# A change to a kernel

A Trainium2 kernel in Tile for eight cores. Each change is traced through the code before it is run; then its result is given, and at the end why.

## The inputs

From the reference program:

~~~python
kernel_name = 'mk_xattn_ffn_d1_seqx_r8_167d5c'
~~~

The reference program's inputs, by name, type and shape, before any split over the cores:

~~~text
x: bfloat16 [32, 128, 128]
ctx_1024: bfloat16 [32, 128, 128]
L0_xattn_Wq: bfloat16 [128, 128]
L0_xattn_bq: bfloat16 [128]
L0_xattn_Wk: bfloat16 [128, 128]
L0_xattn_bk: bfloat16 [128]
L0_xattn_Wv: bfloat16 [128, 128]
L0_xattn_bv: bfloat16 [128]
L0_xattn_Wo: bfloat16 [128, 128]
L0_xattn_bo: bfloat16 [128]
L0_ffn_w_g: bfloat16 [8, 128]
L0_ffn_c_fc: bfloat16 [8, 128, 512]
L0_ffn_c_proj: bfloat16 [8, 512, 128]
~~~

## The kernel

This version passes the check below.

~~~python
import concourse.bass as bass
import concourse.tile as tile
from concourse import mybir
from concourse.masks import make_identity, make_upper_triangular
F32 = mybir.dt.float32
I32 = mybir.dt.int32
BF = mybir.dt.bfloat16
H = mybir.dt.float16
ALU = mybir.AluOpType
ACTF = mybir.ActivationFunctionType
AX = mybir.AxisListType
ET = mybir.EngineType
NB = 4
E = 8
CAP = 1280.0
GROUPS = [list(range(8))]
RSQ8 = 8.0 ** -0.5
DEN_MAX = 1e30
NR = 8
ORDER = """
jk:3:1 jk:3:3 jk:3:2 st:0 jk:3:1 tc:0:0 jk:3:3 wkm tce:0:A pw:0 jk:3:1 st:1
km:0:1 km:1:2 kme:0:A ap:0 tc:1:3 pw:1 vm:0:0 kme:1:A tce:1:V tx:0:1 ones ve:0:A
km:2:3 txe:0:V upper woc jk:2:1 qm:0:2 vm:1:1 wgt:0 qe:0:A ltri wge boc
sx:0:0:0 sx:1:0:1 km:3:2 ap:1 jk:0:4 xb:0 R tx:1:0 ve:1:V sx:0:1:0 txe:1:V kme:2:V
qm:1:1 jk:0:5 xb:1 qe:1:V sx:1:1:1 kme:3:V jk:3:4 sx:2:0:0 sel av:0:0 jk:2:1 av:1:3
nr:0 sx:3:0:1 ct:0:1 nr:1 sx:2:1:0 jk:0:1 cte:0 ct:1:2 jk:0:4 cte:1 wo:0:0 sx:3:1:1
xe:0 jk:2:4 s2:0 t2:0:3 x1h:0 av:2:1 t2e:0:V jk:0:1 pw2:0 ur:2:A:0 nr:2 lgm:0:2
ct:2:0 ur:0:A:1 rt:0 av:3:3 cte:2 ur:1:A:0 nr:3 fl ct:3:1 ur:3:A:1 cte:3 sq:0:V
flm:2 wo:1:0 ur:4:A:0 fle xe:1 sq:2:V dw:0:3 IF:1 x1h:1 t2:1:2 s2:1 ur:5:A:1
t2e:1:V dw:2:0 pw2:1 sq:1:V lgm:1:2 ur:12:A:0 rt:1 dw:1 ur:10:A:1 sq:4:V d1 lr:1
sq:5:V cm:2 ur:6:A:0 cme sq:3:V dw:4:2 cc sq:10:P sq:12:V dw:3 ex ur:7:A:1
d2 go ur:8:A:0 gr dw:5 sq:6:P sp:0:V ai:0:1 ur:11:A:1 sp:2:V ac:0 dw:10:3
sq:8:V ac:2 sq:7:P sc:10 dw:6:2 ev:0 ur:13:A:0 sc:2 ur:14:A:1 sc:3 dw:8:1 sc:6
sq:11:P dw:7 sc:8 ur:15:A:0 sc:7 dw:12:0 sq:13:V ur:9:A:1 em:0 sc:12 dw:11 sq:15:P
sq:14:V dw:13 sc:11 dw:14:2 sq:9:V sc:13 dw:9 sc:14 dw:15 sc:9 sc:15 em:1
"""
def input_shard_spec():
    ax = ("core_a", "core_b", "hbm")
    return {"x": (ax, None, None), "ctx_1024": (ax, None, None)}
def kernel(tc, ins, outs):
    nc = tc.nc
    V, S, G, T = nc.vector, nc.scalar, nc.gpsimd, nc.tensor
    out = outs[0][:]
    ins = {k: v[:] for k, v in ins.items()}
    from contextlib import ExitStack
    with ExitStack() as es:
        es.enter_context(tc.manual_schedule(engines={ET.PE, ET.Activation, ET.DVE, ET.Pool}))
        cst = es.enter_context(tc.tile_pool(name="cst", bufs=1))
        wk = es.enter_context(tc.tile_pool(name="wk", bufs=2))
        ffp = es.enter_context(tc.tile_pool(name="ffp", bufs=3))
        ps = es.enter_context(tc.tile_pool(name="ps", bufs=1, space=bass.MemoryType.PSUM))
        def bank(k, dt=F32):
            return ps.tile([128, 512 if dt == F32 else 1024], dt, tag=f"b{k}", bufs=1, name=f"b{k}")
        def big(k):
            return ps.tile([128, 1024], F32, tag=f"big{k}", bufs=1, name=f"big{k}")
        def act_copy(o, i):
            S.activation(out=o, in_=i, func=ACTF.Copy)
        def dve_copy(o, i):
            V.tensor_copy(out=o, in_=i)
        copy = {"A": act_copy, "V": dve_copy}
        x = cst.tile([128, NB, 128], BF, name="x")
        ctx = cst.tile([128, NB, 128], BF, name="ctx")
        xr = ins["x"].rearrange("b s c -> (b s) c").rearrange("(h p i) c -> p h i c", h=2, i=2)
        cr = ins["ctx_1024"].rearrange("b p c -> p b c")
        wts, bia = {}, {}
        def ldw(n, eng):
            t = cst.tile([128, 128], BF, name="w" + n)
            eng.dma_start(out=t[:], in_=ins["L0_xattn_" + n])
            wts[n] = t
        def ldb(n, eng):
            t = cst.tile([128, 1], BF, name="b" + n)
            eng.dma_start(out=t[:], in_=ins["L0_xattn_" + n].rearrange("(p o) -> p o", o=1))
            bia[n] = t
        nc.sync.dma_start(out=x[:, 0:2, :], in_=xr[:, 0, :, :])
        nc.scalar.dma_start(out=ctx[:, 0:2, :], in_=cr[:, 0:2, :])
        ldw("Wk", nc.sync)
        ldw("Wq", nc.scalar)
        nc.sync.dma_start(out=x[:, 2:4, :], in_=xr[:, 1, :, :])
        nc.sync.dma_start(out=ctx[:, 2:4, :], in_=cr[:, 2:4, :])
        ldb("bq", nc.scalar)
        ldw("Wv", nc.sync)
        ldb("bv", nc.sync)
        ldw("Wo", nc.sync)
        bo = cst.tile([128, 128], BF, name="bo")
        nc.sync.dma_start(out=bo[:], in_=ins["L0_xattn_bo"].partition_broadcast(128))
        wg = cst.tile([8, 128], BF, name="wg")
        nc.sync.dma_start(out=wg[:], in_=ins["L0_ffn_w_g"])
        wfc = cst.tile([128, E, 512], BF, name="wfc")
        wpj = cst.tile([128, E, 4, 128], BF, name="wpj")
        for e0 in (0, 4):
            nc.sync.dma_start(out=wfc[:, e0:e0 + 4, :], in_=ins["L0_ffn_c_fc"][e0:e0 + 4].rearrange("e c f -> c e f"))
            nc.sync.dma_start(
                out=wpj[:, e0:e0 + 4, :, :],
                in_=ins["L0_ffn_c_proj"][e0:e0 + 4].rearrange("e (p j) c -> p e j c", j=4),
            )
        jkt = cst.tile([128, 512], BF, name="jkt")
        V.memset(jkt[:], 0.5)
        identb = cst.tile([128, 128], BF, name="identb")
        make_identity(nc, identb[:])
        mh = cst.tile([128, 2], F32, name="mh")
        half = cst.tile([16, 128], H, name="half")
        G.memset(mh[:], -0.5)
        G.memset(half[:], 0.5)
        cmask = cst.tile([128, 4, 4, 4, 8], BF, name="cmask")
        V.memset(cmask[:], 0.0)
        for m in range(4):
            V.memset(cmask[:, m, :, m, :], 1.0)
        ident = cst.tile([128, 128], H, name="ident")
        V.tensor_copy(out=ident[:], in_=identb[:])
        vaug = cst.tile([128, NB, 16, 9], BF, name="vaug")
        G.memset(vaug[:], 1.0)
        def flat(ap):
            return ap.rearrange("p b t -> p (b t)")
        hs = [slice(0, 2), slice(2, 4)]
        def persistent(name, shape, dt):
            return cst.tile([128] + shape, dt, name=name)
        ctxT = persistent("ctxT", [NB, 128], BF)
        xn = persistent("xn", [NB, 128], H)
        xnT = persistent("xnT", [NB, 128], H)
        Km = persistent("Km", [NB, 4, 128], H)
        QT = persistent("QT", [NB, 128], H)
        Wkm = persistent("Wkm", [4, 128], BF)
        xb = persistent("xb", [NB, 129], F32)
        xn2 = persistent("xn2", [NB, 129], H)
        y = persistent("y", [NB, 128], F32)
        x1h = persistent("x1h", [NB, 128], H)
        items = ORDER.split()
        SUMS = [[u for u in range(8 * h, 8 * h + 8) if f"sc:{u}" in items] for h in range(2)]
        woe = persistent("woe", [129], H)
        boe = persistent("boe", [129], F32)
        xn2T = persistent("xn2T", [NB, 128], H)
        lg = persistent("lg", [NB, E], F32)
        t8 = persistent("t8", [NB, E], F32)
        cT = persistent("cT", [2, 2, 2, 64], H)
        rs2 = persistent("rs2", [NB], F32)
        rs4 = persistent("rs4", [NB], F32)
        ria = persistent("ria", [NB, 16], F32)
        ones = persistent("ones", [128], H)
        ut = persistent("ut", [128], H)
        us = persistent("us", [128], H)
        sel = persistent("sel", [4, 128], H)
        R = persistent("R", [32], F32)
        wgT = persistent("wgT", [8], H)
        ltc = cst.tile([16, 8], H, name="ltc")
        lt = cst.tile([16, 128], H, name="lt")
        oh = persistent("oh", [NB, 2, E], H)
        w = persistent("w", [NB, E], F32)
        ohf = [oh[:, t].rearrange("p k e -> p (k e)") for t in range(NB)]
        ec = cst.tile([16, 16], H, name="ec")
        rk = persistent("rk", [NB, 16], F32)
        wo = persistent("wo", [NB, 2, E], F32)
        dd = persistent("dd", [NB], F32)
        ex = persistent("ex", [NB], F32)
        pp = persistent("pp", [NB, 2], F32)
        cnt = cst.tile([2, 16], H, name="cnt")
        every = [persistent(f"every{h}", [8, 256], BF) for h in range(2)]
        outv = out.rearrange("b s c -> (b s) c").rearrange("(r h p i) c -> h p r (i c)", r=8, h=2, i=2)
        t_ = {}
        def ln_stats(src, key):
            mv = cst.tile([128, 2, 2], F32, name=key + "mv")
            sts = []
            for i in range(2):
                st = cst.tile([128, 6], F32, name=f"{key}st{i}")
                V.bn_stats(out=st[:], in_=src[:, i, :])
                sts.append(st)
            for i in range(2):
                V.bn_aggr(out=mv[:, i, :], in_=sts[i][:])
            rs = cst.tile([128, 2], F32, name=key + "rs")
            V.tensor_scalar_add(out=rs[:], in0=mv[:, :, 1], scalar1=1e-5)
            t_[key] = (mv, rs)
        def ln_pow(key):
            G.tensor_tensor(out=t_[key][1][:], in0=t_[key][1][:], in1=mh[:], op=ALU.pow)
        def centre(src, dst):
            st = cst.tile([128, 6], F32, name=dst.name + "st")
            mv = cst.tile([128, 2], F32, name=dst.name + "mv")
            V.bn_stats(out=st[:], in_=src[:])
            V.bn_aggr(out=mv[:], in_=st[:])
            V.tensor_scalar(out=dst[:, 0:128], in0=src[:], scalar1=mv[:, 0:1], scalar2=None, op0=ALU.subtract)
            V.tensor_copy(out=dst[:, 128:129], in_=mv[:, 0:1])
        def xbias(h):
            mv = t_[f"L{h}"][0]
            xh = xb[:, hs[h], 0:128]
            G.tensor_tensor(out=xh, in0=x[:, hs[h], :], in1=mv[:, :, 0:1].to_broadcast([128, 2, 128]), op=ALU.subtract)
            G.tensor_tensor(out=xh, in0=xh, in1=boe[:, 0:128].unsqueeze(1).to_broadcast([128, 2, 128]), op=ALU.add)
            G.tensor_tensor(out=xb[:, hs[h], 128], in0=mv[:, :, 0], in1=boe[:, 128:129].to_broadcast([128, 2]), op=ALU.add)
        def ln2_stats(h):
            mv = cst.tile([128, 2, 2], F32, name=f"M{h}mv")
            for i in range(2):
                st = wk.tile([128, 6], F32, name=f"M{i}st")
                V.bn_stats(out=st[:], in_=xn2[:, 2 * h + i, 0:128])
                V.bn_aggr(out=mv[:, i, :], in_=st[:])
            t_[f"M{h}"] = mv
        def ln2_pow(h):
            G.tensor_scalar(out=rs2[:, hs[h]], in0=t_[f"M{h}"][:, :, 1], scalar1=1e-5, scalar2=None, op0=ALU.add)
            G.tensor_tensor(out=rs2[:, hs[h]], in0=rs2[:, hs[h]], in1=mh[:], op=ALU.pow)
            G.tensor_tensor(out=rs4[:, hs[h]], in0=rs2[:, hs[h]], in1=rs2[:, hs[h]], op=ALU.mult)
        def y_init(h):
            o = y if len(SUMS[h]) == 8 else x1h
            G.tensor_tensor(out=o[:, hs[h], :], in0=xn2[:, hs[h], 0:128], in1=xn2[:, hs[h], 128:129].to_broadcast([128, 2, 128]),
                            op=ALU.add)
        def ln_apply(src, dst, key):
            mv, rs = t_[key]
            for i in range(2):
                V.tensor_scalar(out=dst[:, i, :], in0=src[:, i, :], scalar1=mv[:, i, 0:1], scalar2=rs[:, i:i + 1],
                                op0=ALU.subtract, op1=ALU.mult)
        def transposes(key, k, src, dt):
            t_[key] = pt = bank(k, dt)
            for i in range(2):
                T.transpose(out=pt[:, i * 128:(i + 1) * 128], in_=src[:, i, :], identity=(identb if dt == BF else ident)[:])
        def wkm():
            V.tensor_tensor(out=Wkm[:], in0=wts["Wk"][:].unsqueeze(1).to_broadcast([128, 4, 128]),
                            in1=cmask[:].rearrange("p m j n d -> p m (j n d)"), op=ALU.mult)
        def km(b, k):
            t_[f"km{b}"] = pk = bank(k)
            for m in range(4):
                T.matmul(out=pk[:, m * 128:(m + 1) * 128], lhsT=Wkm[:, m, :], rhs=ctxT[:, b, :], start=True, stop=True)
        def qm(h, k):
            t_[f"qm{h}"] = pq = bank(k)
            T.matmul(out=pq[:, 0:256], lhsT=wts["Wq"][:], rhs=flat(xnT[:, hs[h], :]), start=True, stop=True)
        def qe(h, e):
            o = QT[:, hs[h], :].rearrange("p b (i q) -> p i b q", i=2)
            i = t_[f"qm{h}"][:, 0:256].rearrange("p (i b q) -> p i b q", i=2, b=2)
            if e == "A":
                S.activation(out=o, in_=i, func=ACTF.Identity, bias=bia["bq"][:])
            else:
                V.tensor_scalar(out=o, in0=i, scalar1=bia["bq"][:], scalar2=None, op0=ALU.add)
        def vm(h, k):
            t_[f"vm{h}"] = pv = bank(k)
            for i in range(2):
                T.matmul(out=pv[:, i * 128:(i + 1) * 128], lhsT=ctxT[:, 2 * h + i, :], rhs=wts["Wv"][:], start=True, stop=True)
        def ve(h, e):
            copy[e](vaug[:, hs[h], :, 0:8], t_[f"vm{h}"][:, 0:256].rearrange("p (b h d) -> p b h d", b=2, h=16))
        def sx(b, jp, k):
            if f"E{b}" not in t_:
                t_[f"E{b}"] = wk.tile([128, 16, 128], BF, name="Et", bufs=3)
            s = big(k)
            for m in range(4):
                for j in (2 * jp, 2 * jp + 1):
                    r = slice(32 * j, 32 * j + 32)
                    T.matmul(out=s[:, (j % 2) * 512 + m * 128:(j % 2) * 512 + m * 128 + 128], lhsT=Km[r, b, m, :],
                             rhs=QT[r, b, :], start=True, stop=True)
            S.activation(out=t_[f"E{b}"][:, 8 * jp:8 * jp + 8, :], in_=s[:].rearrange("p (h q) -> p h q", h=8),
                         func=ACTF.Exp, scale=RSQ8)
        def heads(a):
            return a[:, 0:144].rearrange("p (h d) -> p h d", h=16)
        def av(b, k):
            t_[f"av{b}"] = a = bank(k)
            for h in range(16):
                T.matmul(out=heads(a)[:, h, :], lhsT=t_[f"E{b}"][:, h, :], rhs=vaug[:, b, h, :], start=True, stop=True)
        def normalise(a, ri, cn):
            V.reciprocal(out=ri, in_=heads(a)[:, :, 8])
            V.tensor_tensor(out=cn.rearrange("p (h d) -> p h d", h=16), in0=heads(a)[:, :, 0:8],
                            in1=ri.unsqueeze(2).to_broadcast([128, 16, 8]), op=ALU.mult)
        def nr(b):
            t_[f"cn{b}"] = cn = wk.tile([128, 128], H, name="cn")
            normalise(t_[f"av{b}"], ria[:, b, :], cn[:])
        def ct(b, k):
            t_[f"ct{b}"] = p = bank(k, H)
            T.transpose(out=p[:, 0:128], in_=t_[f"cn{b}"][:], identity=ident[:])
        def cte(b):
            V.tensor_scalar(out=cT[:, b // 2, :, b % 2, :], in0=t_[f"ct{b}"][:, 0:128].rearrange("p (i q) -> p i q", i=2),
                            scalar1=bia["bv"][:], scalar2=None, op0=ALU.add)
        def wom(h, k):
            t_[f"wo{h}"] = po = bank(k)
            for i in range(2):
                T.matmul(out=po[:, i * 129:(i + 1) * 129], lhsT=cT[:, h, i].rearrange("p b q -> p (b q)"), rhs=woe[:],
                         start=True, stop=True)
        def xe(h):
            V.tensor_tensor(out=flat(xn2[:, hs[h], :]), in0=t_[f"wo{h}"][:, 0:258], in1=flat(xb[:, hs[h], :]), op=ALU.add)
        def lgm(h, k):
            t_[f"lg{h}"] = pl = bank(k)
            for i in range(2):
                T.matmul(out=pl[:, i * 8:i * 8 + 8], lhsT=xn2T[:, 2 * h + i, :], rhs=wgT[:], start=True, stop=True)
        def rt(h):
            bs = hs[h]
            lgv = t_[f"lg{h}"][:, 0:16].rearrange("p (i e) -> p i e", i=2)
            for i in range(2):
                V.max(out=t8[:, 2 * h + i, :], in_=lgv[:, i, :])
            V.tensor_tensor(out=oh[:, bs, 0, :], in0=lgv, in1=t8[:, bs, 0:1].to_broadcast([128, 2, E]), op=ALU.is_equal)
            ge = wk.tile([128, 2, E], H, name="ge")
            V.tensor_tensor(out=ge[:], in0=lgv, in1=t8[:, bs, 1:2].to_broadcast([128, 2, E]), op=ALU.is_ge)
            V.tensor_tensor(out=oh[:, bs, 1, :], in0=ge[:], in1=oh[:, bs, 0, :], op=ALU.subtract)
        def fl():
            cl = wk.tile([128, NB, 16], F32, name="cl")
            V.tensor_scalar(out=cl[:], in0=ria[:], scalar1=1e-30, scalar2=DEN_MAX, op0=ALU.max, op1=ALU.min)
            t_["fl"] = f = wk.tile([128, NB * 16], H, name="fl")
            V.tensor_tensor(out=f[:], in0=cl[:].rearrange("p b h -> p (b h)"), in1=ria[:].rearrange("p b h -> p (b h)"),
                            op=ALU.not_equal)
        def flm(k):
            t_["flp"] = pf = bank(k)
            T.matmul(out=pf[:, 0:64], lhsT=ones[:], rhs=t_["fl"][:], start=True, stop=True)
        def fle():
            t_["fi"] = fi = wk.tile([128, 1], I32, name="fi")
            V.tensor_reduce(out=fi[0:1, :], in_=t_["flp"][0:1, 0:64], axis=AX.X, op=ALU.max)
        def cm(k):
            t_["cm"] = pc = bank(k)
            for t in range(NB):
                T.matmul(out=pc[:, 0:16], lhsT=ones[:], rhs=ohf[t], start=(t == 0), stop=(t == NB - 1))
        def cme():
            V.tensor_copy(out=cnt[:], in_=t_["cm"][0:2, 0:16])
        def cc():
            with tc.collective(replica_groups=GROUPS, shared_outs=[ec[:]], sems=1) as c:
                (recv,) = c.sems
                inc = c.remote_dma_broadcast_einops(ec[:], cnt[:], remote_sem=recv, repeat="R p f -> S (R p) f")
                c.wait_inc(recv, inc, acquire=[ec[:]])
        def lr(k):
            t_["lr"] = pr = bank(k)
            for hb in range(2):
                for i in range(2):
                    o = pr[:, (2 * hb + i) * 16:(2 * hb + i) * 16 + 16]
                    mats = [(ones, t) for t in range(2 * hb)] + [(ut, 2 * hb), (ut if i else us, 2 * hb + 1)]
                    for n, (l, t) in enumerate(mats):
                        T.matmul(out=o, lhsT=l[:], rhs=ohf[t], start=(hb + i + n == 0), stop=False,
                                 skip_group_check=True)
        def go():
            pr = t_["lr"]
            T.matmul(out=pr[:, 0:64], lhsT=lt[:], rhs=ec[:].unsqueeze(1).to_broadcast([16, 4, 16]), start=False, stop=False,
                     skip_group_check=True)
            T.matmul(out=pr[:, 0:64].rearrange("p (t k e) -> p t k e", t=4, k=2)[:, :, 1, :], lhsT=half[:],
                     rhs=ec[:, 0:8].unsqueeze(1).to_broadcast([16, 4, 8]), start=False, stop=True, skip_group_check=True)
        def d1():
            G.tensor_tensor(out=dd[:], in0=t8[:, :, 1], in1=t8[:, :, 0], op=ALU.subtract)
            G.tensor_tensor(out=dd[:], in0=dd[:], in1=rs2[:], op=ALU.mult)
        def exq():
            S.activation(out=ex[:], in_=dd[:], func=ACTF.Exp)
        def d2():
            V.tensor_scalar(out=dd[:], in0=ex[:], scalar1=1.0, scalar2=None, op0=ALU.add)
            V.reciprocal(out=dd[:], in_=dd[:])
            V.tensor_tensor(out=pp[:, :, 0], in0=dd[:], in1=rs4[:], op=ALU.mult)
            V.tensor_tensor(out=pp[:, :, 1], in0=ex[:], in1=pp[:, :, 0], op=ALU.mult)
            V.tensor_tensor(out=wo[:], in0=oh[:], in1=pp[:].unsqueeze(3).to_broadcast([128, NB, 2, E]), op=ALU.mult)
        def gr():
            V.scalar_tensor_tensor(out=rk[:].rearrange("p b k -> p (b k)"), in0=t_["lr"][:, 0:64], scalar=CAP,
                                   in1=wo[:].rearrange("p b k e -> p (b k e)"), op0=ALU.is_le, op1=ALU.mult)
            V.tensor_tensor(out=w[:], in0=rk[:, :, 0:8], in1=rk[:, :, 8:16], op=ALU.add)
        A, rs_, yds = {}, {}, {}
        ups, sqs, dws, free = [], [], [], list(range(NR))
        left = [len(s) for s in SUMS]
        accs, sps = {}, {}
        lacc = [4 - len(s) // 2 for s in SUMS]
        mine = {}
        def ur(u, e, k):
            hb, x_ = divmod(u, 8)
            h = big(k)
            for j in range(4):
                T.matmul(out=h[:, j * 256:(j + 1) * 256], lhsT=wfc[:, x_, j::4], rhs=flat(xn2T[:, hs[hb], :]),
                         start=True, stop=True)
            ups.append(u)
            n = free.pop(0)
            rs_[u] = (n, ffp.tile([128, 1024], BF, name=f"r{n}", bufs=1))
            if e == "A":
                S.activation(out=rs_[u][1][:], in_=h[:], func=ACTF.Relu)
            else:
                V.tensor_scalar(out=rs_[u][1][:], in0=h[:], scalar1=0.0, scalar2=None, op0=ALU.max)
        def sq(u, e):
            A[u] = a = cst.tile([128, 4, 256], BF, name=f"A{u}")
            sqs.append(u)
            n, r = rs_[u]
            free.append(n)
            {"V": V, "P": G}[e].tensor_tensor(out=a[:].rearrange("p j t -> p (j t)"), in0=r[:], in1=r[:], op=ALU.mult)
        def down(u):
            for i in range(2):
                c0 = ((u % 2) * 2 + i) * 128
                for j in range(4):
                    T.matmul(out=yds[u // 2][:, c0:c0 + 128], lhsT=A[u][:, j, i * 128:(i + 1) * 128], rhs=wpj[:, u % 8, j, :],
                             start=(j == 0), stop=(j == 3))
        def dw(u, k=None):
            if u % 2 == 0:
                yds[u // 2] = bank(k)
            dws.append(u)
            down(u)
        def sc(u):
            hb, e = divmod(u, 8)
            left[hb] -= 1
            if not left[hb]:
                mine[hb] = cst.tile([128, 256], BF, name=f"mine{hb}")
            for i in range(2):
                t = 2 * hb + i
                c0 = ((u % 2) * 2 + i) * 128
                V.scalar_tensor_tensor(out=y[:, t, :] if left[hb] else mine[hb][:, i * 128:(i + 1) * 128],
                                       in0=yds[u // 2][:, c0:c0 + 128], scalar=w[:, t, e:e + 1], in1=y[:, t, :], op0=ALU.mult,
                                       op1=ALU.add)
        def sp(p, e):
            hb, q = divmod(p, 4)
            sps[p] = s = ffp.tile([128, 2, 2, 128], BF, name="sp", bufs=6)
            if e == "V":
                V.tensor_tensor(out=s[:], in0=yds[p][:].rearrange("p (e b c) -> p e b c", e=2, b=2),
                                in1=w[:, hs[hb], 2 * q:2 * q + 2].rearrange("p b e -> p e b").unsqueeze(3).to_broadcast([128, 2, 2, 128]),
                                op=ALU.mult)
            else:
                for z in range(2):
                    for i in range(2):
                        c0 = (z * 2 + i) * 128
                        S.activation(out=s[:, z, i, :], in_=yds[p][:, c0:c0 + 128], func=ACTF.Copy,
                                     scale=w[:, 2 * hb + i, 2 * q + z:2 * q + z + 1])
        def ai(hb, k):
            accs[hb] = acc = bank(k)
            T.matmul(out=acc[:, 0:256], lhsT=ident[:], rhs=flat(x1h[:, hs[hb], :]), start=True, stop=False, skip_group_check=True)
        def ac(p):
            lacc[p // 4] -= 1
            for z in range(2):
                T.matmul(out=accs[p // 4][:, 0:256], lhsT=identb[:], rhs=sps[p][:, z].rearrange("p b c -> p (b c)"),
                         start=False, stop=(lacc[p // 4] == 0 and z == 1), skip_group_check=True)
        def ev(hb):
            S.activation(out=flat(y[:, hs[hb], :]), in_=accs[hb][:, 0:256], func=ACTF.Copy)
        def em(hb):
            with tc.collective(replica_groups=GROUPS, shared_outs=[every[hb][:]], sems=1) as c:
                (recv,) = c.sems
                inc = c.remote_dma_broadcast_einops(every[hb][:], mine[hb][:], remote_sem=recv, repeat="R p f -> S p R f")
                c.wait_inc(recv, inc, acquire=[every[hb][:]])
            nc.sync.dma_start(out=outv[hb], in_=every[hb][:])
        def slow(k):
            Et = wk.tile([128, 16, 128], BF, name="EtS", bufs=1)
            NM = wk.tile([128, 4, 32], H, name="NM", bufs=1)
            mT = wk.tile([128, 128], H, name="mT", bufs=1)
            ri = wk.tile([128, 16], F32, name="riS", bufs=1)
            cn = wk.tile([128, 128], H, name="cnS", bufs=1)
            cTs = wk.tile([128, NB, 128], H, name="cTs", bufs=1)
            Qs = wk.tile([128, 128], H, name="Qs", bufs=1)
            Ks = wk.tile([128, 4, 128], H, name="Ks", bufs=1)
            Vs = wk.tile([128, 16, 9], BF, name="Vs", bufs=1)
            with tc.For_i(0, NB, 1) as b:
                one = bass.ds(b, 1)
                V.tensor_copy(out=Qs[:], in_=QT[:, one, :].rearrange("p o q -> p (o q)"))
                V.tensor_copy(out=Ks[:].rearrange("p m k -> p (m k)"), in_=Km[:, one, :, :].rearrange("p o m k -> p (o m k)"))
                V.tensor_copy(out=Vs[:].rearrange("p h d -> p (h d)"), in_=vaug[:, one, :, :].rearrange("p o h d -> p (o h d)"))
                V.memset(NM[:], 0.0)
                for j in range(4):
                    s = bank(k)
                    r = slice(32 * j, 32 * j + 32)
                    T.matmul(out=s[:], lhsT=Qs[r, :], rhs=Ks[r, :, :].rearrange("p m k -> p (m k)"), start=True, stop=True)
                    V.tensor_reduce(out=NM[:, j, 0:4], in_=s[:].rearrange("p (m k) -> p m k", m=4), axis=AX.X, op=ALU.max,
                                    negate=True)
                mt = bank(k, H)
                T.transpose(out=mt[:, 0:128], in_=NM[:].rearrange("p j m -> p (j m)"), identity=ident[:])
                V.tensor_copy(out=mT[:], in_=mt[:, 0:128])
                for j in range(4):
                    s = bank(k)
                    r = slice(32 * j, 32 * j + 32)
                    for m in range(4):
                        o = s[:, m * 128:m * 128 + 128]
                        T.matmul(out=o, lhsT=Ks[r, m, :], rhs=Qs[r, :], start=True, stop=False)
                        T.matmul(out=o, lhsT=sel[r, m, :], rhs=mT[r, :], start=False, stop=True)
                    S.activation(out=Et[:, 4 * j:4 * j + 4, :], in_=s[:].rearrange("p (h q) -> p h q", h=4), func=ACTF.Exp,
                                 scale=RSQ8)
                a = bank(k)
                for h in range(16):
                    T.matmul(out=heads(a)[:, h, :], lhsT=Et[:, h, :], rhs=Vs[:, h, :], start=True, stop=True)
                normalise(a, ri[:], cn[:])
                c = bank(k, H)
                T.transpose(out=c[:, 0:128], in_=cn[:], identity=ident[:])
                V.tensor_scalar(out=cTs[:, one, :].rearrange("p o q -> p (o q)"), in0=c[:, 0:128], scalar1=bia["bv"][:],
                                scalar2=None, op0=ALU.add)
            for h in range(2):
                V.tensor_copy(out=cT[:, h], in_=cTs[:, hs[h], :].rearrange("p b (i q) -> p i b q", i=2))
                wom(h, k)
                xe(h)
                if f"rt:{h}" not in done:
                    continue
                ln2_stats(h)
                ln2_pow(h)
                y_init(h)
                transposes("St", k, xn2[:, hs[h], 0:128], H)
                V.tensor_copy(out=flat(xn2T[:, hs[h], :]), in_=t_["St"][:, 0:256])
                lgm(h, k)
                rt(h)
            rS = wk.tile([128, 1024], BF, name="rS", bufs=1)
            for u in ups:
                hb, e = divmod(u, 8)
                r = rS if u in sqs else rs_[u][1]
                for j2 in range(2):
                    h = bank(k)
                    for j in range(2):
                        T.matmul(out=h[:, j * 256:(j + 1) * 256], lhsT=wfc[:, e, 2 * j2 + j::4], rhs=flat(xn2T[:, hs[hb], :]),
                                 start=True, stop=True)
                    S.activation(out=r[:, j2 * 512:(j2 + 1) * 512], in_=h[:], func=ACTF.Relu)
                if u in sqs:
                    V.tensor_tensor(out=A[u][:].rearrange("p j t -> p (j t)"), in0=r[:], in1=r[:], op=ALU.mult)
            for u in dws:
                down(u)
        def fallback(k):
            val = nc.values_load(t_["fi"][0:1, 0:1], engines=(ET.PE, ET.DVE, ET.Activation, ET.Pool, ET.SP), min_val=0, max_val=128,
                                 skip_runtime_bounds_check_because="a count of at most 128 partitions, only compared")
            with tc.If(val > 0):
                slow(k)
        def t2e(h, e):
            copy[e](flat(xn2T[:, hs[h], :]), t_[f"t2{h}"][:, 0:256])
        def upper():
            make_upper_triangular(nc, ut[:], val=1.0, diag=True)
            make_upper_triangular(nc, us[:], val=1.0, diag=False)
        def ltri():
            G.memset(ltc[:], 0.5)
            G.affine_select(out=ltc[:], in_=ltc[:], pattern=[[2, 8]], compare_op=ALU.is_gt, fill=0.0, base=0,
                            channel_multiplier=-1)
            pid = nc.gpsimd.partition_id()
            G.tensor_copy(out=lt[:], in_=ltc[:, bass.ds(pid, 1)].to_broadcast([16, 128]))
        def wgt(k):
            t_["wgt"] = p = bank(k, BF)
            T.transpose(out=p[:, 0:8], in_=wg[:], identity=identb[0:8, 0:8])
        def keep_warm(k, n):
            p = bank(k)
            for _ in range(n):
                T.matmul(out=p[:, 0:256], lhsT=jkt[:, 0:128], rhs=jkt[:, 0:256], start=True, stop=True)
        tasks = {
            "jk": keep_warm,
            "st": lambda h: ln_stats(x[:, hs[h], :], f"L{h}"),
            "pw": lambda h: ln_pow(f"L{h}"),
            "ap": lambda h: ln_apply(x[:, hs[h], :], xn[:, hs[h], :], f"L{h}"),
            "tc": lambda h, k: transposes(f"tc{h}", k, ctx[:, hs[h], :], BF),
            "tce": lambda h, e: copy[e](flat(ctxT[:, hs[h], :]), t_[f"tc{h}"][:, 0:256]),
            "wkm": wkm, "km": km,
            "kme": lambda b, e: copy[e](Km[:, b].rearrange("p m k -> p (m k)"), t_[f"km{b}"][:]),
            "tx": lambda h, k: transposes(f"tx{h}", k, xn[:, hs[h], :], H),
            "txe": lambda h, e: copy[e](flat(xnT[:, hs[h], :]), t_[f"tx{h}"][:, 0:256]),
            "qm": qm, "qe": qe, "vm": vm, "ve": ve, "sx": sx, "av": av, "nr": nr, "ct": ct, "cte": cte, "wo": wom, "xe": xe,
            "s2": ln2_stats, "pw2": ln2_pow,
            "x1h": y_init,
            "t2": lambda h, k: transposes(f"t2{h}", k, xn2[:, hs[h], 0:128], H),
            "t2e": t2e, "lgm": lgm, "rt": rt, "fl": fl, "flm": flm, "fle": fle, "IF": fallback,
            "cm": cm, "cme": cme, "cc": cc, "lr": lr, "go": go, "d1": d1, "ex": exq, "d2": d2, "gr": gr,
            "ur": ur, "sq": sq, "dw": dw, "sc": sc, "sp": sp, "ai": ai, "ac": ac, "ev": ev, "em": em,
            "xb": xbias, "woc": lambda: centre(wts["Wo"], woe), "boc": lambda: centre(bo, boe),
            "ones": lambda: G.memset(ones[:], 1.0),
            "upper": upper, "ltri": ltri,
            "R": lambda: V.tensor_reduce(out=R[:], in_=identb[:].rearrange("p (j m) -> p m j", j=4), axis=AX.X, op=ALU.add),
            "sel": lambda: G.tensor_copy(out=sel[:], in_=R[:, 0:4].unsqueeze(2).to_broadcast([128, 4, 128])),
            "wgt": wgt,
            "wge": lambda: V.tensor_copy(out=wgT[:], in_=t_["wgt"][:, 0:8]),
        }
        done = set()
        for item in items:
            done.add(item)
            name, *args = item.split(":")
            tasks[name](*[int(a) if a.isdigit() else a for a in args])
~~~

## The check

Each version is built for the chip and then run in the instruction-level simulator with its race detector on. The run must end, and the outputs must be finite and agree with the reference within bounds. A version can fail by a data race, a semaphore race, a deadlock, NaN or inf, wrong values, a read of memory that it has not written, or a refusal by the build. The simulator fills memory that was never written with NaN and refuses most reads of bytes that still belong to an earlier tile. Tile gives a tile its slot at its first write; tiles of one tag take their slots in the order in which the code first writes them, while other ready work may be reordered; a deadlock over slots is found when the kernel is built.

## Change 1, to the kernel above

~~~diff
--- before.py
+++ after.py
@@ -18,21 +18,22 @@
 DEN_MAX = 1e30
 NR = 8
 ORDER = """
-jk:3:1 jk:3:3 jk:3:2 st:0 jk:3:1 tc:0:0 jk:3:3 wkm tce:0:A pw:0 jk:3:1 st:1
-km:0:1 km:1:2 kme:0:A ap:0 tc:1:3 pw:1 vm:0:0 kme:1:A tce:1:V tx:0:1 ones ve:0:A
-km:2:3 txe:0:V upper woc jk:2:1 qm:0:2 vm:1:1 wgt:0 qe:0:A ltri wge boc
-sx:0:0:0 sx:1:0:1 km:3:2 ap:1 jk:0:4 xb:0 R tx:1:0 ve:1:V sx:0:1:0 txe:1:V kme:2:V
-qm:1:1 jk:0:5 xb:1 qe:1:V sx:1:1:1 kme:3:V jk:3:4 sx:2:0:0 sel av:0:0 jk:2:1 av:1:3
-nr:0 sx:3:0:1 ct:0:1 nr:1 sx:2:1:0 jk:0:1 cte:0 ct:1:2 jk:0:4 cte:1 wo:0:0 sx:3:1:1
-xe:0 jk:2:4 s2:0 t2:0:3 x1h:0 av:2:1 t2e:0:V jk:0:1 pw2:0 ur:2:A:0 nr:2 lgm:0:2
-ct:2:0 ur:0:A:1 rt:0 av:3:3 cte:2 ur:1:A:0 nr:3 fl ct:3:1 ur:3:A:1 cte:3 sq:0:V
-flm:2 wo:1:0 ur:4:A:0 fle xe:1 sq:2:V dw:0:3 IF:1 x1h:1 t2:1:2 s2:1 ur:5:A:1
-t2e:1:V dw:2:0 pw2:1 sq:1:V lgm:1:2 ur:12:A:0 rt:1 dw:1 ur:10:A:1 sq:4:V d1 lr:1
-sq:5:V cm:2 ur:6:A:0 cme sq:3:V dw:4:2 cc sq:10:P sq:12:V dw:3 ex ur:7:A:1
-d2 go ur:8:A:0 gr dw:5 sq:6:P sp:0:V ai:0:1 ur:11:A:1 sp:2:V ac:0 dw:10:3
-sq:8:V ac:2 sq:7:P sc:10 dw:6:2 ev:0 ur:13:A:0 sc:2 ur:14:A:1 sc:3 dw:8:1 sc:6
-sq:11:P dw:7 sc:8 ur:15:A:0 sc:7 dw:12:0 sq:13:V ur:9:A:1 em:0 sc:12 dw:11 sq:15:P
-sq:14:V dw:13 sc:11 dw:14:2 sq:9:V sc:13 dw:9 sc:14 dw:15 sc:9 sc:15 em:1
+jk:2 jk:4 jk:5 st:0 jk:2 tc:0:3 jk:4 pw:0 tce:0:V wkm jk:3 km:0:0
+ap:0 tc:1:3 st:1 tx:0:1 kme:0:A vm:0:2 jk:1 txe:0:A ve:0:V km:1:0 tce:1:A pw:1
+qm:0:1 woc vm:1:3 qe:0:A km:2:2 ones jk:1 upper kme:1:A boc sx:0:0:0 wgt:1
+sx:1:0:1 wge ltri ap:1 km:3:0 jk:1 R tx:1:1 ve:1:V jk:1 xb:1 sx:1:1:0
+txe:1:V jk:2 kme:2:V qm:1:3 jk:4 qe:1:V sx:0:1:1 jk:6 xb:0 kme:3:V sx:2:0:0 av:1:3
+jk:2 sel av:0:1 nr:1 sx:2:1:1 ct:1:2 nr:0 sx:3:0:0 jk:1 cte:1 ct:0:3 jk:3
+cte:0 wo:0:0 av:2:3 xe:0 sx:3:1:1 s2:0 t2:0:1 x1h:0 jk:3 t2e:0:V nr:2 pw2:0
+jk:1 lgm:0:2 ur:4:A:0 rt:0 ct:2:3 av:3:0 ur:0:A:1 cte:2 nr:3 fl ct:3:3 ur:1:A:0
+cte:3 sq:4:V flm:1 wo:1:2 ur:2:A:1 fle xe:1 dw:4:0 s2:1 x1h:1 t2:1:3 ur:3:A:0
+t2e:1:V pw2:1 sq:0:V lgm:1:1 ur:5:A:1 rt:1 dw:0:2 sq:2:P ur:6:A:0 sq:3:V IF:1 cm:3
+ur:7:A:1 cme lr:3 d1 ur:8:A:0 cc sq:5:V sq:1:P dw:2:1 dw:3 sq:7:V dw:5
+go ex ur:9:A:1 d2 sq:6:P dw:1 ur:10:A:0 gr sp:0:V ai:1:3 ur:11:A:1 sp:1:V
+ai:0:2 sq:8:P ac:0 sq:9:V ac:1 dw:6:1 dw:7 ev:0 sq:11:V ur:12:A:0 sc:4 sq:10:P
+dw:8:2 sc:5 dw:9 sc:6 ur:13:A:1 sc:7 ur:14:A:0 sq:12:P sp:4:V dw:10:0 dw:11 sq:13:V
+ac:4 ur:15:A:1 sp:5:V em:0 dw:12:1 sq:14:V ac:5 dw:13 ev:1 sq:15:V dw:14:2 sc:12
+dw:15 sc:14 sc:13 sc:15 em:1
 """
 def input_shard_spec():
     ax = ("core_a", "core_b", "hbm")
@@ -50,7 +51,7 @@
         ffp = es.enter_context(tc.tile_pool(name="ffp", bufs=3))
         ps = es.enter_context(tc.tile_pool(name="ps", bufs=1, space=bass.MemoryType.PSUM))
         def bank(k, dt=F32):
-            return ps.tile([128, 512 if dt == F32 else 1024], dt, tag=f"b{k}", bufs=1, name=f"b{k}")
+            return ps.tile([128, (384 if k == 3 else 512) * (1 if dt == F32 else 2)], dt, tag=f"b{k}", bufs=1, name=f"b{k}")
         def big(k):
             return ps.tile([128, 1024], F32, tag=f"big{k}", bufs=1, name=f"big{k}")
         def act_copy(o, i):
@@ -497,10 +498,14 @@
         def wgt(k):
             t_["wgt"] = p = bank(k, BF)
             T.transpose(out=p[:, 0:8], in_=wg[:], identity=identb[0:8, 0:8])
-        def keep_warm(k, n):
-            p = bank(k)
+        warm = []
+        def keep_warm(n):
+            if not warm:
+                warm.append(ps.tile([128, 128], F32, tag="warm", bufs=1, name="warm"))
             for _ in range(n):
-                T.matmul(out=p[:, 0:256], lhsT=jkt[:, 0:128], rhs=jkt[:, 0:256], start=True, stop=True)
+                T.matmul(out=warm[0][:], lhsT=jkt[:, 0:128], rhs=jkt[:, 0:128], start=len(warm) == 1, stop=True,
+                         skip_group_check=True)
+                warm.append(0)
         tasks = {
             "jk": keep_warm,
             "st": lambda h: ln_stats(x[:, hs[h], :], f"L{h}"),
~~~

### Trace

1. The diff, hunk by hunk.
- Hunk 1: `ORDER` is rewritten. The bank numbers k, the engine choices and the position of `IF:1` change, and so does the set of `sc`, `sp`, `ac`, `ai` and `ev` items. `jk` now takes one argument.
- Hunk 2: `bank(3)` shrinks to 384 fp32 or 768 two-byte columns. Tags b0, b1 and b2 stay at 512 / 1024.
- Hunk 3: `keep_warm` writes one new PSUM tile `warm` of [128,128] fp32, tag "warm", `bufs=1`. Only the first matmul has `start=True`.

2. PSUM space. Does the new tag fit?
- The Trainium skill, "PSUM — Partial Sum Buffer", gives 8 banks of 2 KiB per partition, 16384 bytes in all.
- Tags in the passing version: b0 to b3 at 2048 bytes each (8192), and big0 and big1 at 1024 × 4 = 4096 bytes each (8192). The total is 16384, so PSUM is exactly full.
- The new ORDER still uses every tag: b0 in `km:0:0`, b1 in `tx:0:1`, b2 in `vm:0:2`, b3 in `tc:0:3`, big0 in `sx:0:0:0`, big1 in `sx:1:0:1`.
- Unpadded bytes after the change: b0 to b2 take 6144, b3 takes 384 × 4 = 1536 (768 × 2 = 1536 as bf16), big0 and big1 take 8192, and warm takes 128 × 4 = 512. The sum is 16384, an exact fit only if warm is placed in the last 512 bytes of b3's bank.
- Tile pads each PSUM tile to a whole bank, and two live tiles do not share a bank. Then b3 still takes 2048 and warm takes another 2048.
- The padded sum is 4 × 2048 + 2 × 4096 + 2048 = 18432 bytes, or nine banks. That is 2048 bytes over the limit.

3. Can warm borrow a bank in time?
- `ps.tile([128, 128], F32, tag="warm", bufs=1, name="warm")` is its own tag in the pool `ps`. The pool is entered once through `es.enter_context` and stays open for the whole kernel.
- Without `offset=`, slots are shared only among tiles of one tag.
- The lifetime also rules out sharing. The tile is created once (`if not warm`), first written at `jk:2`, the first item, and last written at `jk:1` after `pw2:0`.
- Inside that span all six other tags are in use: `sx:3:0:0` (big0), `sx:3:1:1` (big1), `wo:0:0` (b0), `t2:0:1` (b1), `ct:1:2` (b2) and `av:2:3` (b3).
- So the pool needs seven slots totalling nine banks, and the build has eight.

4. Uses of the narrower b3, for bounds.
- `tc:0:3`, `tc:1:3` and `t2:1:3` use columns 0:256 of 768.
- `vm:1:3` and `qm:1:3` use 0:256 of 384.
- `av:1:3` and `av:2:3` use 0:144.
- `ct:0:3`, `ct:2:3` and `ct:3:3` use 0:128.
- `cm:3` uses 0:16, `lr:3` uses 0:64 and `ai:1:3` uses 0:256.
- The 512-column users avoid bank 3. `km` uses banks 0, 0, 2, 0. `dw` uses 0, 2, 1, 1, 2, 0, 1, 2. `slow` runs with k = 1 from `IF:1`.
- No index passes column 384.

5. The `warm` matmuls.
- On the first trip `len(warm) == 1`, so `start=True`, and then `warm.append(0)` runs. Every later trip has `start=False`.
- Each matmul adds 128 × 0.5 × 0.5 = 32 per element. The jk counts sum to 2+4+5+2+4+3+1+1+1+1+2+4+6+2+1+3+3+1 = 46, so the value is at most 1472, which is finite.
- Nothing reads `warm`. `jkt` is written by `V.memset(jkt[:], 0.5)` before the task loop.
- If the tile did share b3's bank, a TensorE write to it would meet readers such as `tce:0:V` of `tc:0:3`. The same Trainium skill page states that disjoint columns of one bank × quadrant still collide between two engines. That would be a bank conflict in the packed layout.

6. The final sums under the new items.
- `SUMS[0]` = {4,5,6,7} and `SUMS[1]` = {12,13,14,15}, so `left` = [4,4] and `lacc` = [2,2]. `y_init` writes `x1h` for both halves.
- Half 0: `ai:0:2` seeds from `x1h`. `ac:0` and `ac:1` add pairs 0 and 1, from `sp:0:V` and `sp:1:V`. `ev:0` writes `y`, then `sc:4` to `sc:7` follow, and `sc:7` fills `mine[0]` before `em:0`. All eight experts are covered.
- Half 1: `ai:1:3`, `sp:4`/`ac:4`, `sp:5`/`ac:5`, `ev:1`, then `sc:12,14,13,15` and `em:1`. All eight experts are covered here too.

7. Bank lifetimes for the down projections.
- `yds[2]` is in b0 from `dw:4:0` and is last read by `sc:5`. The next b0 use is `dw:10:0`, after it.
- `yds[0]` is in b2 from `dw:0:2`, finished by `dw:1` and read by `sp:0:V`. `ai:0:2` follows, `ev:0` reads it, and `dw:8:2` comes after.
- `yds[1]` is in b1 from `dw:2:1` and read by `sp:1:V` before `dw:6:1`. `sc:7` precedes `dw:12:1`.
- b3 runs `cm:3`, `cme`, `lr:3`, `go`, `gr`, `ai:1:3`, each after the previous tile's last reader.
- At `IF:1`, b1 last held `lgm:1:1`, already read by `rt:1`. `dws` = [4, 0] re-run into live tiles in b0 and b2, and their `A[4]` and `A[0]` exist.
- No slot cycle appears here.

8. The relu slots, `NR = 8`.
- In order, outstanding `ur` tiles go 4, 0, 1 (3), `sq:4` (2), 2 and 3 (4), `sq:0` (3), 5 (4), `sq:2` (3), 6 (4), `sq:3` (3), 7 and 8 (5).
- Later the count stays at or below 5, so `free.pop(0)` always finds an entry.
- Each `dw:u` follows its `sq:u`, for example `sq:1:P` before `dw:1` and `sq:15:V` before `dw:15`.

9. The front of ORDER.
- `km:2:2` and `vm:1:3` follow `tce:1:A`.
- `xb:1` follows `st:1` and `boc`, and `xb:0` precedes `xe:0`.
- `Et` has 3 slots. `sx:3:0:0` comes after `av:1:3` and `av:0:1`, which free two of them.
- `km:2:2` holds b2 until `kme:2:V`, and `km:3:0` holds b0 until `kme:3:V`. Neither bank is reused in between.
- These orderings close.

10. Weighing.
- The reordering, the bounds on b3 and the expert sums all hold when traced.
- The one fault that is certain on every schedule is space. With each PSUM tile padded to a bank, the "warm" tag makes 18432 bytes against 16384, and allocation is met at build time, before any instruction runs.
- A bank conflict between `warm` and b3's readers ranks second. It could arise only if the two tiles were packed into one bank.
- The forecast is a refusal by the build for lack of PSUM space.

Verdict before the run: the build refuses it (chance of passing: 17 in 100).

### Result

The version was refused by the build.

~~~text
ValueError: Not enough space for pool "ps" with 18 kb per partition, max_allocated=0 in MemoryType.PSUM. There was 8 banks left
Pool allocated at kernel.py:63
~~~

## Trying a fix

Steps 2 and 3 found it: the message's 18 kb for pool "ps" is their padded 18432 bytes, nine banks, against its 8 banks left. The tag "warm" is the ninth. Warm-up output needs tiles of existing tags, each in a bank whose earlier tile has no use still to come.

~~~diff
--- before.py
+++ after.py
@@ -19,12 +19,12 @@
 NR = 8
 ORDER = """
-jk:2 jk:4 jk:5 st:0 jk:2 tc:0:3 jk:4 pw:0 tce:0:V wkm jk:3 km:0:0
-ap:0 tc:1:3 st:1 tx:0:1 kme:0:A vm:0:2 jk:1 txe:0:A ve:0:V km:1:0 tce:1:A pw:1
-qm:0:1 woc vm:1:3 qe:0:A km:2:2 ones jk:1 upper kme:1:A boc sx:0:0:0 wgt:1
-sx:1:0:1 wge ltri ap:1 km:3:0 jk:1 R tx:1:1 ve:1:V jk:1 xb:1 sx:1:1:0
-txe:1:V jk:2 kme:2:V qm:1:3 jk:4 qe:1:V sx:0:1:1 jk:6 xb:0 kme:3:V sx:2:0:0 av:1:3
-jk:2 sel av:0:1 nr:1 sx:2:1:1 ct:1:2 nr:0 sx:3:0:0 jk:1 cte:1 ct:0:3 jk:3
-cte:0 wo:0:0 av:2:3 xe:0 sx:3:1:1 s2:0 t2:0:1 x1h:0 jk:3 t2e:0:V nr:2 pw2:0
-jk:1 lgm:0:2 ur:4:A:0 rt:0 ct:2:3 av:3:0 ur:0:A:1 cte:2 nr:3 fl ct:3:3 ur:1:A:0
+jk:2:2 jk:2:4 jk:2:5 st:0 jk:2:2 tc:0:3 jk:2:4 pw:0 tce:0:V wkm jk:2:3 km:0:0
+ap:0 tc:1:3 st:1 tx:0:1 kme:0:A vm:0:2 jk:0:1 txe:0:A ve:0:V km:1:0 tce:1:A pw:1
+qm:0:1 woc vm:1:3 qe:0:A km:2:2 ones jk:1:1 upper kme:1:A boc sx:0:0:0 wgt:1
+sx:1:0:1 wge ltri ap:1 km:3:0 jk:1:1 R tx:1:1 ve:1:V jk:3:1 xb:1 sx:1:1:0
+txe:1:V jk:1:2 kme:2:V qm:1:3 jk:1:4 qe:1:V sx:0:1:1 jk:1:6 xb:0 kme:3:V sx:2:0:0 av:1:3
+jk:2:2 sel av:0:1 nr:1 sx:2:1:1 ct:1:2 nr:0 sx:3:0:0 jk:0:1 cte:1 ct:0:3 jk:2:3
+cte:0 wo:0:0 av:2:3 xe:0 sx:3:1:1 s2:0 t2:0:1 x1h:0 jk:2:3 t2e:0:V nr:2 pw2:0
+jk:0:1 lgm:0:2 ur:4:A:0 rt:0 ct:2:3 av:3:0 ur:0:A:1 cte:2 nr:3 fl ct:3:3 ur:1:A:0
 cte:3 sq:4:V flm:1 wo:1:2 ur:2:A:1 fle xe:1 dw:4:0 s2:1 x1h:1 t2:1:3 ur:3:A:0
 t2e:1:V pw2:1 sq:0:V lgm:1:1 ur:5:A:1 rt:1 dw:0:2 sq:2:P ur:6:A:0 sq:3:V IF:1 cm:3
@@ -499,12 +499,8 @@
             t_["wgt"] = p = bank(k, BF)
             T.transpose(out=p[:, 0:8], in_=wg[:], identity=identb[0:8, 0:8])
-        warm = []
-        def keep_warm(n):
-            if not warm:
-                warm.append(ps.tile([128, 128], F32, tag="warm", bufs=1, name="warm"))
+        def keep_warm(k, n):
+            p = bank(k)
             for _ in range(n):
-                T.matmul(out=warm[0][:], lhsT=jkt[:, 0:128], rhs=jkt[:, 0:128], start=len(warm) == 1, stop=True,
-                         skip_group_check=True)
-                warm.append(0)
+                T.matmul(out=p[:, 0:128], lhsT=jkt[:, 0:128], rhs=jkt[:, 0:128], start=True, stop=True)
         tasks = {
             "jk": keep_warm,
~~~

Without the tag "warm" the padded total is 4 × 2048 + 2 × 4096 = 16384 bytes, exactly eight banks. The new risk is a slot cycle: each `jk` now takes a bank, and a tile there with a later use could deadlock. Walking `ORDER`, every chosen bank's last reader is already written, for example `jk:1:1` after `qe:0:A` and after `wge`. What remains is a fault in the rewritten order that the refusal hid. Chance of passing: 88 in 100.

The patched version passed the check.

The run confirms that six tags fit the banks and that the rewritten `ORDER` passes with the warm matmuls in b0 to b3; nothing was run on a chip. The patch cures the fault for the check. It gives up the single persistent warm tile and its one `start=True`, and each `jk` may now wait for, or hold up, its bank's neighbours. The 384-column b3 stays but saves no space.

## Why change 1 failed

The deciding rule is Tile's: without `offset=`, each tag of a PSUM pool has its own `bufs` slots (here one), each rounded up to whole banks, and it keeps them while the pool is open. The Trainium skill, "PSUM — Partial Sum Buffer", gives the size of a bank and how many there are. Narrowing `bank(3)` therefore freed nothing. Before the change `keep_warm` took `p = bank(k)`, a tile of an existing tag, so the pool was full but not over.

On a chip. The build refuses this version, so no program exists and nothing reaches a chip.

The trace in hindsight. Steps 2 and 3 decided it: the padded sum and the lack of any tag to share with hold.

The result settles the doubt of steps 2 and 10: Tile does not pack `warm` into the 512 bytes taken from b3. The second-ranked fault of steps 5 and 10, a bank conflict between `warm` and b3's readers, needed that packing and could not arise. In the patched version each `jk` writes its own tile of a bank tag, so it takes turns with that bank's other tiles. That version also ran the new item order, with only the bank numbers of `jk` added, and it passed.

To carry over. When a change adds a tag to a PSUM pool in Tile, count whole 2 KiB banks per slot against the 8 available, not bytes. Narrowing a tile within its bank frees nothing. A scratch tile in a full pool can reuse an existing tag at a point where that tag's earlier tile has no use still to come in the code; without `offset=`, a tag of its own needs a whole bank freed elsewhere.
